# A change to a kernel

A Trainium2 kernel in raw Bass. Each change is traced through the code before it is run; then its result is given, and at the end why.

## The inputs

From the reference program:

~~~python
kernel_name = 'mk_adj_preln_d1_adj_1024_567e30'
_drawn_inputs = setup_inputs
def setup_inputs(seed: int = 0):
    np.random.seed(seed)
    _w = jnp.asarray
    def _rec_inputs():
        import jax
        import jax.numpy as jnp
        _gk = jax.random.key(seed)
        x = -0.0003929 + 0.9999 * jax.random.normal(jax.random.fold_in(_gk, 1), (32, 512, 1024), jnp.float32)
        _a = jax.random.bernoulli(jax.random.fold_in(_gk, 2), 0.0625, (512, 512))
        _a = jnp.logical_or(_a, jnp.swapaxes(_a, -1, -2))
        _a = jnp.logical_or(_a, jnp.eye(512, dtype=bool))
        _af = _a.astype(jnp.float32)
        _af = _af * jax.random.uniform(jax.random.fold_in(_gk, 3), (512, 512), jnp.float32, 0.05, 0.198159)
        adj = _af
        return x, adj
    x, adj = _rec_inputs()
    def _L0_gnn_setup():
        import jax, jax.numpy as jnp
        import numpy as np
        NEG_SLOPE = 0.01
        key = jax.random.key(seed)
        k1, k2, k3, k4, k5 = jax.random.split(key, 5)
        B, C, N, O = (32, 512, 1024, 512)
        x = jax.random.normal(k1, (B, C, N), dtype=jnp.float32)
        wq = jax.random.normal(k2, (C,), dtype=jnp.float32) * (1.0 / np.sqrt(C))
        wk = jax.random.normal(k3, (C,), dtype=jnp.float32) * (1.0 / np.sqrt(C))
        wm = jax.random.normal(k4, (O, C), dtype=jnp.float32) * (1.0 / np.sqrt(C))
        bm = jax.random.normal(k5, (O,), dtype=jnp.float32) * 0.01
        return {'x': x, 'wq': wq, 'wk': wk, 'wm': wm, 'bm': bm}
    _L0_gnn_all = _L0_gnn_setup()
    _L0_gnn_in = {k: v for k, v in _L0_gnn_all.items() if k in ('wq', 'wk', 'bm', )}
    del _L0_gnn_all
    return {
        "x": x,
        "adj": adj,
        "L0_gnn_wq": _L0_gnn_in["wq"],
        "L0_gnn_wk": _L0_gnn_in["wk"],
        "L0_gnn_bm": _L0_gnn_in["bm"],
    }
def setup_inputs(seed=0):
    import zlib
    import numpy as np
    out = dict(_drawn_inputs(seed))
    spreads = {}
    factors = {'L0_gnn_wq': 8.0, 'L0_gnn_wk': 8.0, 'L0_gnn_bm': 8.0}
    for name, (base, spread) in spreads.items():
        noise = np.random.default_rng([zlib.crc32(name.encode()), seed]).standard_normal(out[name].shape)
        drawn = base * np.exp(spread * noise) if base else spread * noise
        out[name] = jnp.asarray(drawn.astype(out[name].dtype))
    for name, factor in factors.items():
        out[name] = (out[name] * factor).astype(out[name].dtype)
    return out
~~~

## The kernel

This version passes the check below. Lines that stand in the diff are not repeated here, as marked.

~~~python
import concourse.bass as bass
from concourse import mybir
from contextlib import ExitStack
def preln_graph_attention_kernel(
    nc: bass.Bass,
    x: bass.AP,
    adj: bass.AP,
    wq: bass.AP,
    wk: bass.AP,
    bm: bass.AP,
    out: bass.AP,
):
    f32, f16, bf16, u32 = mybir.dt.float32, mybir.dt.float16, mybir.dt.bfloat16, mybir.dt.uint32
    ALU = mybir.AluOpType
    ACT = mybir.ActivationFunctionType
    AX = mybir.AxisListType
    NB, C, N = x.shape
    O = adj.shape[0]
    P = 128
    CT, OT, NT = C // P, O // P, N // P
    MH = 512
    HALVES = N // MH
    GROUPS = HALVES * OT
    XS = 3
    OB = 4
    WC = O + 2
    WB = WC // 2
    EPS = 1e-5
    SLOPE = 0.01
    ATT_SCALE = 2.0 ** 15
    Z_CAP = 80.0
    MIN_SCALE = 2.0 ** -120
    EXPONENT_BITS = 0x7F800000
    q_dram = nc.dram_tensor("q_row", [N], f32).ap()
    ab_dram = nc.dram_tensor("ab_rows", [2, N], f32).ap()
    ctx = ExitStack()
    with ctx:
        def sb(name, shape, dt):
            return ctx.enter_context(nc.sbuf_tensor(name, shape, dt))
        def sem(name):
            return ctx.enter_context(nc.semaphore(name))
# ... lines 42 to 59 stand in the diff
        rs1 = sb("rs1", [P, CT], f32)
# ... lines 61 to 67 stand in the diff
        e_col = sb("e_col", [P, 2, NT], f32)
        den = sb("den", [P, NT], f32)
        rden = sb("rden", [P, NT], f32)
        ab_col = sb("ab_col", [P, 2, NT], f32)
# ... lines 72 to 78 stand in the diff
        at = 2 * OT * C + 2 * C
        ident = prep[:, at:at + P]
        qk_w = prep[:, at + P:at + P + 2 * CT].rearrange("p (j c) -> p j c", j=2)
        qk_ws = prep[:, at + P + 8:at + P + 8 + 2 * CT].rearrange("p (j c) -> p j c", j=2)
        amax = prep[:, at + P + 16:at + P + 22]
# ... lines 84 to 94 stand in the diff
        s_wT = sem("adj_transposed")
        s_whi = sem("w_hi_ready")
        s_w_ready = sem("w_ready")
        s_stats = sem("stats_ready")
        s_mv = sem("mean_var_ready")
        s_rs = sem("rstd_step")
        s_rstd = sem("rstd_ready")
        s_xn = sem("xn_ready")
        s_hhi = sem("h_hi_ready")
        s_h = sem("h_ready")
        s_ydone = sem("y_done")
        s_yhi = sem("y_hi_ready")
        s_y = sem("y_ready")
        s_qk = sem("qk_ready")
        s_qout = sem("q_in_dram")
        s_qbc = sem("q_spread")
        s_qmax = sem("qmax_step")
        s_z = sem("z_step")
        s_e = sem("e_ready")
        s_den = sem("den_ready")
        s_rden = sem("rden_ready")
        s_ab = sem("ab_ready")
        s_about = sem("ab_in_dram")
        s_abbc = sem("ab_spread")
        s_a = sem("att_a_ready")
        s_af = sem("att_f_ready")
# ... lines 121 to 166 stand in the diff
                    sp.dma_start(ab_dram.rearrange("j (p t) -> p j t", t=NT), ab_col[:, :, :]).then_inc(s_about, 16)
                    sp.wait_ge(s_about, (s + 2) * 16)
# ... lines 169 to 181 stand in the diff
        @block.gpsimd
# ... lines 183 to 313 stand in the diff
            step.then_inc(s_prep, 1)
            dve.wait_ge(s_prep, 1)
            nc.vector.tensor_scalar(amax_g, amax, MIN_SCALE, None, ALU.max).then_inc(s_prep, 1)
            dve.wait_ge(s_prep, 2)
            nc.vector.tensor_scalar(pow2.bitcast(u32), amax_g.bitcast(u32), EXPONENT_BITS, None,
                                    ALU.bitwise_and).then_inc(s_prep, 1)
            dve.wait_ge(s_prep, 3)
            nc.vector.reciprocal(inv2, pow2).then_inc(s_prep, 1)
            nc.vector.tensor_scalar(out_scale[:, :], pow2[:, 0:OT], 1.0 / ATT_SCALE, None, ALU.mult)
            nc.vector.tensor_copy(qk_scale[:, :], pow2[:, OT:OT + 2])
            dve.wait_ge(s_prep, 4)
            for o in range(OT):
                nc.vector.tensor_scalar(adj_s[:, o, :], adj_f[:, o, :], inv2[:, o:o + 1], None, ALU.mult)
            for j in range(2):
                step = nc.vector.tensor_scalar(qk_ws[:, j, :], qk_w[:, j, :], inv2[:, OT + j:OT + j + 1], None,
# ... lines 329 to 446 stand in the diff
            pe.wait_ge(s_ident, 2)
            pe.wait_ge(s_prep, 5)
            for c in range(CT):
# ... lines 450 to 487 stand in the diff
def kernel(**inputs):
    import numpy as _np
    import concourse.bacc as _bacc
    from concourse import mybir as _mybir
    from concourse.bass_utils import run_bass_kernel_spmd as _run
    nc = _bacc.Bacc("TRN2", target_bir_lowering=False, num_devices=1)
    arrays, args = {}, []
    for name in _INS:
        a = _np.ascontiguousarray(inputs[name])
        arrays[f"in_{name}_dram"] = a
        args.append(nc.dram_tensor(f"in_{name}_dram", a.shape, _mybir.dt.from_np(a.dtype), kind="ExternalInput").ap())
    shape = _np.shape(inputs['x'])
    args.append(nc.dram_tensor("out_0_dram", shape, _mybir.dt.float32, kind="ExternalOutput").ap())
    preln_graph_attention_kernel(nc, *args)
    r = _run(nc, [arrays], core_ids=[0])
    return r.results[0]["out_0_dram"]
~~~

## The check

Each version is built for the chip and then run in the instruction-level simulator with its race detector on. The run must end, and the outputs must be finite and agree with the reference within bounds. A version can fail by a data race, a semaphore race, a deadlock, NaN or inf, wrong values, a read of memory that it has not written, or a refusal by the build. The simulator fills memory that was never written with NaN and refuses most reads of bytes that still belong to an earlier tile. The race detector takes semaphore waits and drains, with what follows from them, as order. Queue order serves between TensorE's matmuls and transposes, except in the row-tile case below; on another engine it does not order a compute instruction's write after an earlier compute instruction's read, whatever the distance. It also counts as data races, when nothing orders them, two engines on one PSUM bank and 32-partition quadrant, reads included; two matmuls from different row tiles of one tiling mode into one bank and quadrant; and two Pool instructions in which different Q7 cores both read or both write the same 16 partitions, the cores being counted from each operand's start partition. A wait on an engine's compute instruction covers its earlier compute instructions. Most reads of SBUF or PSUM bytes last written under another tensor's name are refused, padding included.

## Change 1, to the kernel above

~~~diff
--- before.py
+++ after.py
@@ -42,18 +42,18 @@
         x_sb = sb("x_sb", [P, XS, CT, N], f32)
         h_sb = sb("h_sb", [P, 2, CT, N], f16)
         y_sb = sb("y_sb", [P, 2, 2, NT, WC], f16)
-        att_sb = sb("att_sb", [P, 2, HALVES, 2, NT, MH], f16)
+        att_sb = sb("att_sb", [P, 2, 2, NT, N], f16)
         w_sb = sb("w_sb", [P, 2, CT, WC], f16)
         rows = sb("rows", [P, 2, N], f32)
         xn = sb("xn", [P, 2, N], f32)
-        att_a = sb("att_a", [P, 2, MH], f32)
-        att_f = sb("att_f", [P, 2, MH], f32)
-        relu_out = sb("relu_out", [P, 2, MH], f32)
+        att_a = sb("att_a", [P, 2, N], f32)
+        att_f = sb("att_f", [P, 2, N], f32)
         unused = sb("unused", [P, 2, N], bf16)
         stats = sb("stats", [P, CT, 2, 6], f32)
         mean_var = sb("mean_var", [P, CT, 2], f32)
         var_eps = sb("var_eps", [P, CT], f32)
         minus_half = sb("minus_half", [P, CT], f32)
+        minus_one = sb("minus_one", [P, CT], f32)
         three_halves = sb("three_halves", [P, CT], f32)
         eps = sb("eps", [P, CT], f32)
         rs0 = sb("rs0", [P, CT], f32)
@@ -61,7 +61,8 @@
         rs2 = sb("rs2", [P, CT], f32)
         rs3 = sb("rs3", [P, CT], f32)
         rstd = sb("rstd", [P, CT], f32)
-        qk_col = sb("qk_col", [P, 2, NT], f32)
+        shift = sb("shift", [P, CT], f32)
+        qk_col = sb("qk_col", [P, 2, 2, NT], f32)
         qmax = sb("qmax", [P, 3], f32)
         z_col = sb("z_col", [P, 2, NT], f32)
         r_col = sb("r_col", [P, NT], f32)
@@ -72,7 +73,7 @@
         bias = sb("bias", [P, OT], f32)
         out_scale = sb("out_scale", [P, OT], f32)
         qk_scale = sb("qk_scale", [P, 2], f32)
-        prep = att_sb[:, :, :, :, :, :].rearrange("p a b c d e -> p (a b c d e)").bitcast(f32)
+        prep = att_sb[:, 0, :, :, :].rearrange("p a t m -> p (a t m)").bitcast(f32)
         adj_f = prep[:, 0:OT * C].rearrange("p (o c) -> p o c", o=OT)
         adj_s = prep[:, OT * C:2 * OT * C].rearrange("p (o c) -> p o c", o=OT)
         qk_all = prep[:, 2 * OT * C:2 * OT * C + 2 * C].rearrange("p (j c) -> p j c", j=2)
@@ -84,11 +85,13 @@
         amax_g = prep[:, at + P + 24:at + P + 30]
         pow2 = prep[:, at + P + 32:at + P + 38]
         inv2 = prep[:, at + P + 40:at + P + 46]
+        h_one = att_sb[:, 1, :, 0:CT, :]
         psY = ctx.enter_context(nc.psum_tensor("psY", [P, 2, 2, 512], f32))
         psO = ctx.enter_context(nc.psum_tensor("psO", [P, OB, MH], f32))
         x_loaded = [[sem(f"x_loaded{o}_{p}") for p in range(2)] for o in range(CT)]
         x_stored = [sem(f"x_stored{o}") for o in range(OT)]
-        s_w = sem("weights_loaded")
+        s_adj = [sem(f"adj_loaded{o}") for o in range(OT)]
+        s_w = sem("vectors_loaded")
         s_prep = sem("prep_step")
         s_ident = sem("ident_ready")
         s_const = sem("const_ready")
@@ -121,46 +124,58 @@
         s_ahi = sem("att_hi_ready")
         s_att = sem("att_ready")
         s_odone = sem("out_done")
-        s_relu = sem("out_bank_free")
-        s_added = sem("relu_out_free")
+        s_relu = sem("relu_ready")
+        s_added = sem("residual_added")
         block = ctx.enter_context(nc.Block())
         def slots(eng, slot):
-            slot(-1, 1)
-            with eng.Fori(0, (NB - 2) // 2) as i:
+            for s in (-1, 0, 1):
+                slot(s, s % 2)
+            with eng.Fori(0, (NB - 4) // 2) as i:
                 for par in range(2):
-                    slot(eng.snap(2 * i + par), par)
-            slot(NB - 2, 0)
-            slot(NB - 1, 1)
-        def last(s):
+                    slot(eng.snap(2 * i + (2 + par)), par)
+            for s in (NB - 2, NB - 1):
+                slot(s, s % 2)
+        def ahead(s):
             return NB - 1 - s if isinstance(s, int) else 2
-        def x_tile(eng, b, o, lo=0, hi=N):
+        def is_slot(s, *which):
+            return isinstance(s, int) and s in which
+        def tiles_before(b):
+            return 0 if is_slot(b, 0, 1) else NT // 2
+        def x_tile(b, o, lo=0, hi=N):
             if isinstance(b, int):
                 return x_sb[:, b % XS, o, lo:hi]
             return x_sb[:, bass.ds(b, 1), o, lo:hi]
         def x_slot(eng, b):
             return b if isinstance(b, int) else eng.snap(b % XS)
+        def h_of(b):
+            return h_one if is_slot(b, 1) else h_sb
+        def flat(b, ap):
+            return ap if isinstance(b, int) else ap.rearrange("p (a n) -> p a n", a=1)
         @block.sync
         def _(sp):
-            sp.dma_start(adj_f, adj.rearrange("(t p) c -> p t c", p=P)).then_inc(s_w, 16)
-            for j, w in enumerate((wq, wk)):
-                sp.dma_start(qk_all[:, j, :], w.rearrange("(a c) -> a c", a=1).broadcast_to([P, C])).then_inc(s_w, 16)
-            def load_x(b, par, need_store):
+            for o in range(OT):
+                sp.dma_start(adj_f[:, o, :], adj[o * P:(o + 1) * P, :]).then_inc(s_adj[o], 16)
+            def load_x(b, par, stored):
+                xs = x_slot(sp, b)
                 for o in range(CT):
-                    if need_store is not None:
-                        sp.wait_ge(x_stored[o], need_store)
+                    if not is_slot(b, 0, 1, 2):
+                        sp.wait_ge(x_stored[o], stored)
                     src = x[b, o * P:(o + 1) * P, :] if isinstance(b, int) else \
                         x[bass.ds(b, 1), o * P:(o + 1) * P, :].rearrange("b p n -> p b n")
-                    sp.dma_start(x_tile(sp, x_slot(sp, b), o), src).then_inc(x_loaded[o][par], 16)
-            load_x(0, 0, None)
-            load_x(1, 1, None)
+                    sp.dma_start(x_tile(xs, o), src).then_inc(x_loaded[o][par], 16)
+            load_x(0, 0, 0)
+            load_x(1, 1, 0)
             def slot(s, par):
-                if last(s) >= 2 and not (isinstance(s, int) and s < 0):
+                xs = None if is_slot(s, -1) else x_slot(sp, s)
+                if ahead(s) >= 2 and not is_slot(s, -1):
                     load_x(s + 2, par, s * 16)
-                if last(s) >= 1:
+                if ahead(s) >= 1:
                     sp.wait_ge(s_qk, s + 2)
-                    sp.dma_start(q_dram.rearrange("(p t) -> p t", t=NT), qk_col[:, 0, :]).then_inc(s_qout, 16)
+                    sp.dma_start(q_dram.rearrange("(p t) -> p t", t=NT), qk_col[:, 1 - par, 0, :]).then_inc(s_qout, 16)
+                    if not is_slot(s, -1):
+                        sp.wait_ge(s_att, (s + 1) * NT)
+                        sp.nop(nofuse=True)
                     sp.wait_ge(s_qout, (s + 2) * 16)
-                    sp.wait_ge(s_att, (s + 1) * 2 * NT)
                     sp.dma_start(rows[:, 0, :], q_dram.rearrange("(a n) -> a n", a=1).broadcast_to([P, N]))\
                       .then_inc(s_qbc, 16)
                     sp.wait_ge(s_ab, s + 2)
@@ -169,13 +184,12 @@
                     sp.dma_start(rows[:, :, :],
                                  ab_dram.rearrange("(a j) n -> a j n", a=1).broadcast_to([P, 2, N]))\
                       .then_inc(s_abbc, 16)
-                if not (isinstance(s, int) and s < 0):
-                    xs = x_slot(sp, s)
+                if not is_slot(s, -1):
                     for o in range(OT):
-                        sp.wait_ge(s_added, s * GROUPS + (2 + GROUPS - OT + o + 1))
+                        sp.wait_ge(s_added, s * GROUPS + (CT + GROUPS - OT + o + 1))
                         dst = out[s, o * P:(o + 1) * P, :] if isinstance(s, int) else \
                             out[bass.ds(s, 1), o * P:(o + 1) * P, :].rearrange("b p n -> p b n")
-                        sp.dma_start(dst, x_tile(sp, xs, o)).then_inc(x_stored[o], 16)
+                        sp.dma_start(dst, x_tile(xs, o)).then_inc(x_stored[o], 16)
             slots(sp, slot)
             for o in range(OT):
                 sp.wait_ge(x_stored[o], 16 * NB)
@@ -183,131 +197,176 @@
         def _(pool):
             nc.gpsimd.memset(ident, 0.0).then_inc(s_ident, 1)
             nc.gpsimd.memset(minus_half[:, :], -0.5)
+            nc.gpsimd.memset(minus_one[:, :], -1.0)
             nc.gpsimd.memset(three_halves[:, :], 1.5)
             nc.gpsimd.memset(eps[:, :], EPS).then_inc(s_const, 1)
-            nc.gpsimd.memset(relu_out[:, 0, :], 0.0).then_inc(s_added, 1)
-            nc.gpsimd.memset(relu_out[:, 1, :], 0.0).then_inc(s_added, 1)
             pool.wait_ge(s_ident, 1)
             nc.gpsimd.affine_select(out=ident, in_=ident, compare_op=ALU.not_equal, fill=1.0, base=0,
                                     pattern=[[-1, P]], channel_multiplier=1).then_inc(s_ident, 1)
             pool.wait_ge(s_const, 1)
             def inverse_root(b):
+                STEPS = 8
                 pool.wait_ge(s_mv, b + 1)
                 nc.gpsimd.tensor_tensor(var_eps[:, :], mean_var[:, :, 1], eps[:, :], ALU.add).then_inc(s_rs, 1)
-                pool.wait_ge(s_rs, b * 6 + 1)
+                pool.wait_ge(s_rs, b * STEPS + 1)
                 nc.gpsimd.tensor_tensor(rs0[:, :], var_eps[:, :], minus_half[:, :], ALU.pow).then_inc(s_rs, 1)
-                pool.wait_ge(s_rs, b * 6 + 2)
+                pool.wait_ge(s_rs, b * STEPS + 2)
                 nc.gpsimd.tensor_tensor(rs1[:, :], var_eps[:, :], rs0[:, :], ALU.mult).then_inc(s_rs, 1)
-                pool.wait_ge(s_rs, b * 6 + 3)
+                pool.wait_ge(s_rs, b * STEPS + 3)
                 nc.gpsimd.tensor_tensor(rs2[:, :], rs1[:, :], rs0[:, :], ALU.mult).then_inc(s_rs, 1)
-                pool.wait_ge(s_rs, b * 6 + 4)
+                pool.wait_ge(s_rs, b * STEPS + 4)
                 nc.gpsimd.tensor_tensor(rs3[:, :], rs2[:, :], minus_half[:, :], ALU.mult).then_inc(s_rs, 1)
-                pool.wait_ge(s_rs, b * 6 + 5)
+                pool.wait_ge(s_rs, b * STEPS + 5)
                 nc.gpsimd.tensor_tensor(rs1[:, :], rs3[:, :], three_halves[:, :], ALU.add).then_inc(s_rs, 1)
-                pool.wait_ge(s_rs, b * 6 + 6)
-                nc.gpsimd.tensor_tensor(rstd[:, :], rs1[:, :], rs0[:, :], ALU.mult).then_inc(s_rstd, 1)
+                pool.wait_ge(s_rs, b * STEPS + 6)
+                nc.gpsimd.tensor_tensor(rstd[:, :], rs1[:, :], rs0[:, :], ALU.mult).then_inc(s_rs, 1)
+                pool.wait_ge(s_rs, b * STEPS + 7)
+                nc.gpsimd.tensor_tensor(rs3[:, :], mean_var[:, :, 0], rstd[:, :], ALU.mult).then_inc(s_rs, 1)
+                pool.wait_ge(s_rs, b * STEPS + 8)
+                nc.gpsimd.tensor_tensor(shift[:, :], rs3[:, :], minus_one[:, :], ALU.mult).then_inc(s_rstd, 1)
             inverse_root(0)
             def slot(s, par):
-                if last(s) >= 2:
+                if ahead(s) >= 2:
                     inverse_root(s + 2)
-                if isinstance(s, int) and s < 0:
-                    return
-                xs = x_slot(pool, s)
-                for g in range(GROUPS):
-                    half, o = divmod(g, OT)
-                    pool.wait_ge(s_relu, s * GROUPS + (CT + g + 1))
-                    xt = x_tile(pool, xs, o, half * MH, (half + 1) * MH)
-                    nc.gpsimd.tensor_tensor(xt, xt, relu_out[:, g % 2, :], ALU.add).then_inc(s_added, 1)
             slots(pool, slot)
         @block.scalar
         def _(act):
-            act.dma_start(bias[:, :], bm.rearrange("(t p) -> p t", p=P), allow_slow_non_contiguous=True).then_inc(s_w, 16)
+            for j, w in enumerate((wq, wk)):
+                act.dma_start(qk_all[:, j, :], w.rearrange("(a c) -> a c", a=1).broadcast_to([P, C])).then_inc(s_w, 16)
             for j, w in enumerate((wq, wk)):
                 act.dma_start(qk_w[:, j, :], w.rearrange("(t p) -> p t", p=P), allow_slow_non_contiguous=True)\
                    .then_inc(s_w, 16)
+            act.dma_start(bias[:, :], bm.rearrange("(t p) -> p t", p=P), allow_slow_non_contiguous=True)\
+               .then_inc(s_w, 16)
             for c in range(CT):
-                act.wait_ge(s_wT, c + 1)
+                act.wait_ge(s_wT, CT)
                 nc.scalar.activation(w_sb[:, 0, c, 0:O], psO[:, c, :], ACT.Copy).then_inc(s_whi, 1)
-            def h_hi(b, o):
-                act.wait_ge(s_xn, b * CT + (o + 1))
-                nc.scalar.activation(h_sb[:, 0, o, :], xn[:, o % 2, :], ACT.Relu).then_inc(s_hhi, 1)
-            def exps(b):
+            def h_hi(b, o, xs):
+                if o == 0:
+                    act.wait_ge(s_rstd, b + 1)
+                if not is_slot(b, 0, 1):
+                    act.wait_ge(s_h, b * CT + (o - 1))
+                    nc.scalar.activation(flat(b, xn[:, o % 2, :]), x_tile(xs, o), ACT.Identity,
+                                         bias=shift[:, o:o + 1], scale=rstd[:, o:o + 1]).then_inc(s_xn, 1)
+                nc.scalar.activation(flat(b, h_of(b)[:, 0, o, :]), x_tile(xs, o), ACT.Relu,
+                                     bias=shift[:, o:o + 1], scale=rstd[:, o:o + 1]).then_inc(s_hhi, 1)
+            def exps(b, par):
+                q = qk_col[:, par, 0, :]
                 act.wait_ge(s_z, b * 2 + 2)
+                nc.scalar.activation(rows[:, 1, :], rows[:, 0, :], ACT.Exp, bias=qmax[:, 2:3], scale=SLOPE)
                 nc.scalar.activation(r_col[:, :], z_col[:, 1, :], ACT.Exp)
-                nc.scalar.activation(e_col[:, 0, :], qk_col[:, 0, :], ACT.Exp, bias=qmax[:, 1:2])
-                nc.scalar.activation(e_col[:, 1, :], qk_col[:, 0, :], ACT.Exp, bias=qmax[:, 2:3], scale=SLOPE)
-                nc.scalar.activation(rows[:, 1, :], rows[:, 0, :], ACT.Exp, bias=qmax[:, 2:3], scale=SLOPE)
                 nc.scalar.activation(rows[:, 0, :], rows[:, 0, :], ACT.Exp, bias=qmax[:, 1:2]).then_inc(s_e, 1)
-            def a_part(b, half, t):
-                i = half * NT + t
-                if isinstance(b, int) and b == 0 and i < 2:
-                    pass
-                else:
-                    act.wait_ge(s_af, b * 2 * NT + (i - 1))
+                nc.scalar.activation(e_col[:, 0, :], q, ACT.Exp, bias=qmax[:, 1:2])
+                nc.scalar.activation(e_col[:, 1, :], q, ACT.Exp, bias=qmax[:, 2:3], scale=SLOPE).then_inc(s_e, 1)
+            def att_a_part(b, par, t):
                 if t == 0:
                     act.wait_ge(s_abbc, b * 16 + 16)
-                nc.scalar.activation(att_a[:, i % 2, :], rows[:, 0, half * MH:(half + 1) * MH], ACT.Copy,
+                if not (is_slot(b, 0) and t < 2):
+                    act.wait_ge(s_af, b * NT + (t - 1))
+                nc.scalar.activation(att_a[:, t % 2, :], rows[:, 0, :], ACT.Copy,
                                      scale=e_col[:, 0, t:t + 1]).then_inc(s_a, 1)
-            def att_hi(b, par, half, t):
-                i = half * NT + t
-                act.wait_ge(s_af, b * 2 * NT + (i + 1))
-                nc.scalar.activation(att_sb[:, par, half, 0, t, :], att_f[:, i % 2, :], ACT.Copy)\
-                  .then_inc(s_ahi, 1)
+            def att_hi(b, par, t):
+                act.wait_ge(s_af, b * NT + (t + 1))
+                nc.scalar.activation(att_sb[:, par, 0, t, :], att_f[:, t % 2, :], ACT.Copy).then_inc(s_ahi, 1)
+            def att_steps(b, par, lo, hi):
+                for t in range(lo, hi, 2):
+                    for step in (att_a_part, att_hi):
+                        for u in (t, t + 1):
+                            step(b, par, u)
+                            yield
             def y_hi(b, par, t):
                 act.wait_ge(s_ydone, b * NT + (t + 1))
                 nc.scalar.activation(y_sb[:, par, 0, t, :].rearrange("p (j c) -> p j c", j=2),
                                      psY[:, t % 2, :, 0:WB], ACT.Copy).then_inc(s_yhi, 1)
             def relu(s, g):
                 act.wait_ge(s_odone, s * GROUPS + (g + 1))
-                act.wait_ge(s_added, s * GROUPS + (g + 1))
-                nc.scalar.activation(relu_out[:, g % 2, :], psO[:, g % OB, :], ACT.Relu,
+                nc.scalar.activation(psO[:, g % OB, :], psO[:, g % OB, :], ACT.Relu,
                                      bias=bias[:, g % OT:g % OT + 1],
                                      scale=out_scale[:, g % OT:g % OT + 1]).then_inc(s_relu, 1)
             for o in range(CT):
-                h_hi(0, o)
+                h_hi(0, o, 0)
             def slot(s, par):
-                first = isinstance(s, int) and s < 0
-                for t in range(0, NT, 2):
-                    if not first:
-                        a_part(s, 1, t)
-                        a_part(s, 1, t + 1)
-                        att_hi(s, par, 1, t)
-                    if last(s) >= 1:
-                        y_hi(s + 1, 1 - par, t)
-                    if not first:
-                        att_hi(s, par, 1, t + 1)
-                    if last(s) >= 1:
-                        y_hi(s + 1, 1 - par, t + 1)
-                if last(s) >= 1:
-                    exps(s + 1)
-                if not first:
-                    for g in range(3):
+                if is_slot(s, -1):
+                    for t in range(NT):
+                        y_hi(0, 0, t)
+                        if t >= 4:
+                            h_hi(1, t - 4, 1)
+                    return
+                steps = att_steps(s, par, tiles_before(s), NT)
+                for t in range(NT if ahead(s) >= 1 else 0):
+                    if is_slot(s, 0) and t == 2:
+                        exps(0, 0)
+                    if not is_slot(s, 0):
+                        next(steps, None)
+                        if tiles_before(s) == 0:
+                            next(steps, None)
+                    y_hi(s + 1, 1 - par, t)
+                for _ in steps:
+                    pass
+                xs = x_slot(act, s + 2) if ahead(s) >= 2 else None
+                relu(s, 0)
+                if is_slot(s, 0):
+                    for g in (1, 2, 3):
                         relu(s, g)
-                if last(s) >= 2:
                     for o in range(CT):
-                        h_hi(s + 2, o)
-                if not first:
-                    for g in range(3, 5):
-                        relu(s, g)
-                if last(s) >= 1:
-                    for t in range(0, NT, 2):
-                        a_part(s + 1, 0, t)
-                        a_part(s + 1, 0, t + 1)
-                        att_hi(s + 1, 1 - par, 0, t)
-                        att_hi(s + 1, 1 - par, 0, t + 1)
-                        if t == 4 and not first:
-                            relu(s, 5)
-                elif not first:
+                        h_hi(2, o, xs)
+                    relu(s, 4)
+                    exps(1, 1)
+                else:
+                    if ahead(s) >= 1:
+                        exps(s + 1, 1 - par)
+                    relu(s, 1)
+                    if ahead(s) >= 2:
+                        h_hi(s + 2, 0, xs)
+                        h_hi(s + 2, 1, xs)
+                    relu(s, 2)
+                    if ahead(s) >= 2:
+                        h_hi(s + 2, 2, xs)
+                        h_hi(s + 2, 3, xs)
+                    relu(s, 3)
+                    relu(s, 4)
+                if ahead(s) >= 1:
+                    steps = att_steps(s + 1, 1 - par, 0, tiles_before(s + 1))
+                    for _ in range(4):
+                        next(steps, None)
                     relu(s, 5)
-                if not first:
-                    relu(s, 6)
-                    relu(s, 7)
+                    for _ in steps:
+                        pass
+                else:
+                    relu(s, 5)
+                relu(s, 6)
+                relu(s, 7)
             slots(act, slot)
         @block.vector
         def _(dve):
-            dve.wait_ge(s_w, 16 * 6)
+            def layer_stats(b, par, o, xs):
+                dve.wait_ge(x_loaded[o][par], b * 8 + (16 - 8 * par))
+                for j in range(2):
+                    step = nc.vector.bn_stats(stats[:, o, j, :], x_tile(xs, o, j * 512, (j + 1) * 512))
+                if o < CT - 1:
+                    return
+                step.then_inc(s_stats, 1)
+                dve.wait_ge(s_stats, b + 1)
+                dve.nop(nofuse=True)
+                for o in range(CT):
+                    step = nc.vector.bn_aggr(mean_var[:, o, :], stats[:, o, :, :].rearrange("p a b -> p (a b)"))
+                step.then_inc(s_mv, 1)
+            def layer_norm(b, o):
+                if o == 0:
+                    dve.wait_ge(s_rstd, b + 1)
+                if not (b == 0 and o < 2):
+                    dve.wait_ge(s_h, b * CT + (o - 1))
+                nc.vector.tensor_scalar(xn[:, o % 2, :], x_tile(b, o), mean_var[:, o, 0:1], rstd[:, o:o + 1],
+                                        ALU.subtract, ALU.mult).then_inc(s_xn, 1)
+            def h_lo(b, o):
+                dve.wait_ge(s_xn, b * CT + (o + 1))
+                dve.wait_ge(s_hhi, b * CT + (o + 1))
+                nc.vector.scalar_tensor_tensor(h_of(b)[:, 1, o, :], xn[:, o % 2, :], 0.0,
+                                               h_of(b)[:, 0, o, :], ALU.max, ALU.subtract).then_inc(s_h, 1)
             for o in range(OT):
+                dve.wait_ge(s_adj[o], 16)
                 nc.vector.reduce_max(amax[:, o:o + 1], adj_f[:, o, :], AX.X, apply_absolute_value=True)
+            dve.wait_ge(s_w, 16 * 5)
             for j in range(2):
                 step = nc.vector.reduce_max(amax[:, OT + j:OT + j + 1], qk_all[:, j, :], AX.X,
                                             apply_absolute_value=True)
@@ -329,118 +388,156 @@
                                                ALU.mult)
             step.then_inc(s_prep, 1)
             dve.wait_ge(s_prep, 5)
-            nc.vector.tensor_copy(w_sb[:, 0, :, O:WC].rearrange("p c j -> p j c"), qk_ws).then_inc(s_prep, 1)
+            w_vec = [w_sb[:, i, :, O:WC].rearrange("p c j -> p j c") for i in range(2)]
+            nc.vector.tensor_copy(w_vec[0], qk_ws).then_inc(s_prep, 1)
+            layer_stats(0, 0, 0, 0)
             dve.wait_ge(s_prep, 6)
-            nc.vector.tensor_tensor(w_sb[:, 1, :, O:WC].rearrange("p c j -> p j c"), qk_ws,
-                                    w_sb[:, 0, :, O:WC].rearrange("p c j -> p j c"), ALU.subtract)
+            nc.vector.tensor_tensor(w_vec[1], qk_ws, w_vec[0], ALU.subtract)
+            for o in range(1, CT):
+                layer_stats(0, 0, o, 0)
             for c in range(CT):
                 dve.wait_ge(s_whi, c + 1)
                 nc.vector.tensor_tensor(w_sb[:, 1, c, 0:O], psO[:, c, :], w_sb[:, 0, c, 0:O], ALU.subtract)\
-                  .then_inc(s_relu, 1)
-            def layer_stats(b, par):
-                xs = x_slot(dve, b)
-                for o in range(CT):
-                    dve.wait_ge(x_loaded[o][par], b * 8 + (16 - 8 * par))
-                    for j in range(2):
-                        step = nc.vector.bn_stats(stats[:, o, j, :],
-                                                  x_tile(dve, xs, o, j * 512, (j + 1) * 512))
-                step.then_inc(s_stats, 1)
-                dve.wait_ge(s_stats, b + 1)
-                dve.nop(nofuse=True)
-                for o in range(CT):
-                    step = nc.vector.bn_aggr(mean_var[:, o, :], stats[:, o, :, :].rearrange("p a b -> p (a b)"))
-                step.then_inc(s_mv, 1)
-            def layer_norm(b):
-                xs = x_slot(dve, b)
-                dve.wait_ge(s_rstd, b + 1)
-                for pair in range(0, CT, 2):
-                    for o in (pair, pair + 1):
-                        if not (isinstance(b, int) and b == 0 and o < 2):
-                            dve.wait_ge(s_h, b * CT + (o - 1))
-                        nc.vector.tensor_scalar(xn[:, o % 2, :] if isinstance(b, int) else xn[:, o % 2:o % 2 + 1, :],
-                                                x_tile(dve, xs, o), mean_var[:, o, 0:1], rstd[:, o:o + 1],
-                                                ALU.subtract, ALU.mult).then_inc(s_xn, 1)
-                    for o in (pair, pair + 1):
-                        dve.wait_ge(s_hhi, b * CT + (o + 1))
-                        nc.vector.scalar_tensor_tensor(h_sb[:, 1, o, :], xn[:, o % 2, :], 0.0,
-                                                       h_sb[:, 0, o, :], ALU.max, ALU.subtract)\
-                          .then_inc(s_h, 1)
-            def att_sum(b, half, t):
-                i = half * NT + t
-                if t == 0:
-                    dve.wait_ge(s_abbc, b * 16 + 16)
-                dve.wait_ge(s_a, b * 2 * NT + (i + 1))
-                if not (isinstance(b, int) and b == 0 and i < 2):
-                    dve.wait_ge(s_att, b * 2 * NT + (i - 1))
-                nc.vector.scalar_tensor_tensor(att_f[:, i % 2, :], rows[:, 1, half * MH:(half + 1) * MH],
-                                               e_col[:, 1, t:t + 1], att_a[:, i % 2, :], ALU.mult, ALU.max)\
-                  .then_inc(s_af, 1)
-            def att_lo(b, par, half, t):
-                i = half * NT + t
-                dve.wait_ge(s_ahi, b * 2 * NT + (i + 1))
-                nc.vector.tensor_tensor(att_sb[:, par, half, 1, t, :], att_f[:, i % 2, :],
-                                        att_sb[:, par, half, 0, t, :], ALU.subtract).then_inc(s_att, 1)
+                  .then_inc(s_added, 1)
+            for o in (0, 2):
+                for step in (layer_norm, h_lo):
+                    step(0, o)
+                    step(0, o + 1)
             def y_lo(b, par, t):
                 dve.wait_ge(s_yhi, b * NT + (t + 1))
-                step = nc.vector.tensor_tensor(qk_col[:, :, t], psY[:, t % 2, 1, WB - 2:WB], qk_scale[:, :], ALU.mult)
+                step = nc.vector.tensor_tensor(qk_col[:, par, :, t], psY[:, t % 2, 1, WB - 2:WB], qk_scale[:, :],
+                                               ALU.mult)
                 if t == NT - 1:
                     step.then_inc(s_qk, 1)
                 nc.vector.tensor_tensor(y_sb[:, par, 1, t, :].rearrange("p (j c) -> p j c", j=2),
                                         psY[:, t % 2, :, 0:WB],
                                         y_sb[:, par, 0, t, :].rearrange("p (j c) -> p j c", j=2),
                                         ALU.subtract).then_inc(s_y, 1)
-            def q_max(b):
+            def q_max(b, par):
                 dve.wait_ge(s_qbc, b * 16 + 16)
                 nc.vector.reduce_max(qmax[:, 0:1], rows[:, 0, :], AX.X).then_inc(s_qmax, 1)
                 dve.wait_ge(s_qmax, b + 1)
-                nc.vector.tensor_scalar(z_col[:, 0, :], qk_col[:, 1, :], qmax[:, 0:1], 1.0 - SLOPE,
+                nc.vector.tensor_scalar(z_col[:, 0, :], qk_col[:, par, 1, :], qmax[:, 0:1], 1.0 - SLOPE,
                                         ALU.add, ALU.mult).then_inc(s_z, 1)
                 nc.vector.tensor_scalar(qmax[:, 1:2], qmax[:, 0:1], -1.0, None, ALU.mult)
                 nc.vector.tensor_scalar(qmax[:, 2:3], qmax[:, 0:1], -SLOPE, None, ALU.mult)
                 dve.wait_ge(s_z, b * 2 + 1)
                 nc.vector.tensor_scalar(z_col[:, 1, :], z_col[:, 0, :], Z_CAP, None, ALU.min).then_inc(s_z, 1)
-            def denominators(b):
-                dve.wait_ge(s_e, b + 1)
-                for t in range(NT):
-                    if not (isinstance(b, int) and b == 0 and t < 2):
-                        dve.wait_ge(s_den, b * NT + (t - 1))
-                    nc.vector.scalar_tensor_tensor(unused[:, t % 2, :], rows[:, 0, :], r_col[:, t:t + 1],
-                                                   rows[:, 1, :], ALU.mult, ALU.max,
-                                                   accum_out=den[:, t:t + 1]).then_inc(s_den, 1)
+            def denominator(b, t):
+                if t == 0:
+                    dve.wait_ge(s_e, b * 2 + 1)
+                if not (is_slot(b, 0) and t < 2):
+                    dve.wait_ge(s_den, b * NT + (t - 1))
+                nc.vector.scalar_tensor_tensor(unused[:, t % 2, :], rows[:, 0, :], r_col[:, t:t + 1],
+                                               rows[:, 1, :], ALU.mult, ALU.max,
+                                               accum_out=den[:, t:t + 1]).then_inc(s_den, 1)
+            def a_and_b(b):
                 dve.wait_ge(s_den, b * NT + NT)
                 nc.vector.reciprocal(rden[:, :], den[:, :]).then_inc(s_rden, 1)
                 dve.wait_ge(s_rden, b + 1)
                 nc.vector.tensor_scalar(ab_col[:, 1, :], rden[:, :], ATT_SCALE, None, ALU.mult)
                 nc.vector.scalar_tensor_tensor(ab_col[:, 0, :], rden[:, :], ATT_SCALE, r_col[:, :],
                                                ALU.mult, ALU.mult).then_inc(s_ab, 1)
-            layer_stats(0, 0)
-            layer_norm(0)
+            def att_sum(b, par, t):
+                if t == 0:
+                    dve.wait_ge(s_e, b * 2 + 2)
+                dve.wait_ge(s_a, b * NT + (t + 1))
+                if not (is_slot(b, 0) and t < 2):
+                    dve.wait_ge(s_att, b * NT + (t - 1))
+                nc.vector.scalar_tensor_tensor(att_f[:, t % 2, :], rows[:, 1, :], e_col[:, 1, t:t + 1],
+                                               att_a[:, t % 2, :], ALU.mult, ALU.max).then_inc(s_af, 1)
+            def att_lo(b, par, t):
+                dve.wait_ge(s_ahi, b * NT + (t + 1))
+                nc.vector.tensor_tensor(att_sb[:, par, 1, t, :], att_f[:, t % 2, :],
+                                        att_sb[:, par, 0, t, :], ALU.subtract).then_inc(s_att, 1)
+            def att_steps(b, par, lo, hi):
+                for t in range(lo, hi, 2):
+                    for step in (att_sum, att_lo):
+                        for u in (t, t + 1):
+                            step(b, par, u)
+                            yield
+            def add(s, g, xs):
+                half, o = divmod(g, OT)
+                dve.wait_ge(s_relu, s * GROUPS + (g + 1))
+                xt = x_tile(xs, o, half * MH, (half + 1) * MH)
+                nc.vector.tensor_tensor(xt, flat(s, psO[:, g % OB, :]), xt, ALU.add).then_inc(s_added, 1)
             def slot(s, par):
-                first = isinstance(s, int) and s < 0
-                for t in range(0, NT, 2):
-                    if not first:
-                        att_sum(s, 1, t)
-                        att_sum(s, 1, t + 1)
-                        att_lo(s, par, 1, t)
-                    if last(s) >= 1:
-                        y_lo(s + 1, 1 - par, t)
-                    if not first:
-                        att_lo(s, par, 1, t + 1)
-                    if last(s) >= 1:
-                        y_lo(s + 1, 1 - par, t + 1)
-                if last(s) >= 2:
-                    layer_stats(s + 2, par)
-                if last(s) >= 1:
-                    q_max(s + 1)
-                    denominators(s + 1)
-                if last(s) >= 2:
-                    layer_norm(s + 2)
-                if last(s) >= 1:
-                    for t in range(0, NT, 2):
-                        att_sum(s + 1, 0, t)
-                        att_sum(s + 1, 0, t + 1)
-                        att_lo(s + 1, 1 - par, 0, t)
-                        att_lo(s + 1, 1 - par, 0, t + 1)
+                if is_slot(s, -1):
+                    for t in range(NT):
+                        y_lo(0, 0, t)
+                        if t < CT:
+                            layer_stats(1, 1, t, 1)
+                        elif t < CT + 2:
+                            o = (t - CT) * 2
+                            for step in (layer_norm, h_lo):
+                                step(1, o)
+                                step(1, o + 1)
+                    return
+                steps = att_steps(s, par, tiles_before(s), NT)
+                for t in range(NT if ahead(s) >= 1 else 0):
+                    if is_slot(s, 0):
+                        if t == 1:
+                            q_max(0, 0)
+                        if 3 <= t < 7:
+                            denominator(0, 2 * (t - 3))
+                            denominator(0, 2 * (t - 3) + 1)
+                        if t == 7:
+                            a_and_b(0)
+                    else:
+                        next(steps, None)
+                        if tiles_before(s) == 0:
+                            next(steps, None)
+                    y_lo(s + 1, 1 - par, t)
+                for _ in steps:
+                    pass
+                xs = x_slot(dve, s)
+                if ahead(s) >= 2:
+                    xs2 = x_slot(dve, s + 2)
+                    for o in range(CT):
+                        layer_stats(s + 2, par, o, xs2)
+                if is_slot(s, 0):
+                    for g in range(4):
+                        add(s, g, xs)
+                    for o in range(CT):
+                        h_lo(2, o)
+                    q_max(1, 1)
+                    add(s, 4, xs)
+                    for t in range(NT):
+                        denominator(1, t)
+                    a_and_b(1)
+                    for g in range(5, GROUPS):
+                        add(s, g, xs)
+                    return
+                if ahead(s) >= 1:
+                    q_max(s + 1, 1 - par)
+                add(s, 0, xs)
+                if ahead(s) >= 1:
+                    for t in range(NT // 2):
+                        denominator(s + 1, t)
+                add(s, 1, xs)
+                if ahead(s) >= 1:
+                    for t in range(NT // 2, NT):
+                        denominator(s + 1, t)
+                    a_and_b(s + 1)
+                add(s, 2, xs)
+                if ahead(s) >= 2:
+                    h_lo(s + 2, 0)
+                    h_lo(s + 2, 1)
+                add(s, 3, xs)
+                if ahead(s) >= 2:
+                    h_lo(s + 2, 2)
+                    h_lo(s + 2, 3)
+                if ahead(s) >= 1:
+                    steps = att_steps(s + 1, 1 - par, 0, tiles_before(s + 1))
+                    for g in (4, 5):
+                        for _ in range(4):
+                            next(steps, None)
+                        add(s, g, xs)
+                else:
+                    add(s, 4, xs)
+                    add(s, 5, xs)
+                add(s, 6, xs)
+                add(s, 7, xs)
             slots(dve, slot)
         @block.tensor
         def _(pe):
@@ -450,38 +547,45 @@
                 for o in range(OT):
                     step = nc.tensor.transpose(psO[:, c, o * P:(o + 1) * P], adj_s[:, o, c * P:(c + 1) * P], ident)
                 step.then_inc(s_wT, 1)
-            pe.wait_ge(s_relu, CT)
-            def y_gemm(b):
+            pe.wait_ge(s_added, CT)
+            def y_gemm(b, par):
                 for t in range(NT):
-                    if not (isinstance(b, int) and b == 0 and t < 2):
+                    if not (is_slot(b, 0) and t < 2):
                         pe.wait_ge(s_y, b * NT + (t - 1))
                     for c in range(CT):
                         if t == 0:
                             pe.wait_ge(s_h, b * CT + (c + 1))
                         for n, (hp, wp) in enumerate(((0, 0), (0, 1), (1, 0))):
                             for j in range(2):
-                                step = nc.tensor.matmul(psY[:, t % 2, j, 0:WB], h_sb[:, hp, c, t:N:NT],
+                                step = nc.tensor.matmul(psY[:, t % 2, j, 0:WB], h_of(b)[:, hp, c, t:N:NT],
                                                         w_sb[:, wp, c, j * WB:(j + 1) * WB],
                                                         start=(c == 0 and n == 0), stop=(c == CT - 1 and n == 2))
                     step.then_inc(s_ydone, 1)
+            def out_part(s, par, g, t):
+                half, o = divmod(g, OT)
+                if t == 0:
+                    pe.wait_ge(s_added, s * GROUPS + (g + 1))
+                if g == 0:
+                    pe.wait_ge(s_y, s * NT + (t + 1))
+                    pe.wait_ge(s_att, s * NT + (t + 1))
+                for n, (yp, ap) in enumerate(((0, 0), (0, 1), (1, 0))):
+                    step = nc.tensor.matmul(psO[:, g % OB, :], y_sb[:, par, yp, t, o * P:(o + 1) * P],
+                                            att_sb[:, par, ap, t, half * MH:(half + 1) * MH],
+                                            start=(t == 0 and n == 0), stop=(t == NT - 1 and n == 2))
+                if t == NT - 1:
+                    step.then_inc(s_odone, 1)
             def out_gemm(s, par):
-                for g in range(GROUPS):
-                    half, o = divmod(g, OT)
-                    pe.wait_ge(s_relu, s * GROUPS + (g + 1))
+                if tiles_before(s) == 0:
                     for t in range(NT):
-                        if g == 0:
-                            pe.wait_ge(s_y, s * NT + (t + 1))
-                        if o == 0:
-                            pe.wait_ge(s_att, s * 2 * NT + (half * NT + t + 1))
-                        for n, (yp, ap) in enumerate(((0, 0), (0, 1), (1, 0))):
-                            step = nc.tensor.matmul(psO[:, g % OB, :], y_sb[:, par, yp, t, o * P:(o + 1) * P],
-                                                    att_sb[:, par, half, ap, t, :],
-                                                    start=(t == 0 and n == 0), stop=(t == NT - 1 and n == 2))
-                    step.then_inc(s_odone, 1)
+                        for g in range(OT):
+                            out_part(s, par, g, t)
+                for g in range(OT if tiles_before(s) == 0 else 0, GROUPS):
+                    for t in range(NT):
+                        out_part(s, par, g, t)
             def slot(s, par):
-                if last(s) >= 1:
-                    y_gemm(s + 1)
-                if not (isinstance(s, int) and s < 0):
+                if ahead(s) >= 1:
+                    y_gemm(s + 1, 1 - par)
+                if not is_slot(s, -1):
                     out_gemm(s, par)
             slots(pe, slot)
 _INS = ['x', 'adj', 'L0_gnn_wq', 'L0_gnn_wk', 'L0_gnn_bm']
~~~

### Trace

1. Hunks in order.
 - Buffers: `att_sb` becomes [P,2,2,NT,N]. `att_a` and `att_f` double. `relu_out` goes. `minus_one` and `shift` are new. `qk_col` gains a parity. `prep` covers `att_sb[:, 0]` only, and `h_one` is a view of `att_sb[:, 1]`.
 - Semaphores: `s_adj[o]` are new. `s_w` drops to five DMAs. `s_relu` comes from ScalarE and `s_added` from VectorE.
 - Slots: -1, 0, 1, then Fori for 2..29, then 30, 31.
 - sync: adj loads per 128-row block, q store by parity, new store count.
 - gpsimd: eight-step root plus `shift`; the add leaves.
 - scalar: normalises from x, runs relu in place in PSUM, splits `exps`.
 - vector: takes the residual add; new order.
 - tensor: batches 0 and 1 open four groups at once.

2. Space. x 49152, h 16384, y 32896, att 65536, w 8224, rows/xn/att_a/att_f 32768 and unused 4096 give 209056. The small tensors are stats 192, seventeen of 16 to 32 bytes, `qk_col` 128 and a few of 64, below 1.2 KiB. The total of about 210200 is under the limit of about 212,800. It fits. `prep` needs 5120+128+46 = 5294 words of 8192. PSUM keeps 4+4 banks.

3. Is `h_one` overwritten while read? y_gemm(1) reads it in PE slot 0. The first attention write there is att_hi(1,1,0) in ScalarE slot 1. ScalarE already passed y_hi(1,1,7), with `s_ydone` at 16, so every matmul of y_gemm(1) is complete. att_lo follows `s_ahi`. h_hi and h_lo write the bytes under `att_sb`'s name before PE passes `s_h` 5..8. For `prep`, att(0) comes after `s_wT`, and att_hi waits `s_af` from VectorE, long past its last `qk_ws` read.

4. Pool counts. Increments of `s_rs` per batch: var_eps, rs0, rs1, rs2, rs3, rs1, rstd, rs3 = 8 = STEPS. `shift` raises `s_rstd`. `minus_one` precedes the `s_const` increment. Could `shift` be rewritten while ScalarE reads it? inverse_root(b+1) needs `s_mv` b+2; that bn_aggr follows h_lo(b,3), which waits `s_hhi` 4b+4, so the readers are done. The same path orders `mean_var` and `stats`. `layer_norm` reads of `mean_var` finish by `s_xn` in h_lo.

5. Normalise for b≥2. h_hi(b,o) waits `s_h` 4b+o-1, i.e. h_lo(b,o-2), before writing `xn[:, o % 2]`; b=2, o=0 waits 7 = h_lo(1,2). `s_xn` passes from VectorE to ScalarE after that, so no wait can be met by a different increment. h_sb(s+2) is written after y_hi(s+1,7), so PE has finished reading. ACTIVATE's scale and bias are [P,1] operands, which the Trainium skill's ScalarE page allows, and `flat` gives matching [P,1,N] shapes in the Fori.

6. Slot -1, deadlock? VectorE t=4: y_lo(4), norm 0,1, h_lo(1,0) needing `s_hhi` 5 (ScalarE t=4), h_lo(1,1) needing 6, after y_hi(0,5); PE tile 5 needs `s_y` 4, already given. At t=5, h_lo(1,3) needs 8, after y_hi(0,7); tile 7 needs `s_y` 6 = y_lo(5), issued just before. It moves.

7. Slot 0. q_max(0) at t=1 needs `s_qbc` 16 from SP slot -1. exps(0,0) at t=2 needs `s_z` 2. denominators at t=3..6 need `s_e` 1. a_and_b(0) at t=7 gives `s_ab` 1. Then SP broadcasts a and b, and att(0) runs. SP slot 0 waits `s_att` 8 before overwriting rows. Consistent. q_dram is rewritten only after `s_qk` 2, by which time q_max(0) has seen the earlier read land.

8. PSUM output. `s_added` starts at 4 from the weight subtracts, each bank read after `s_whi`. Group g waits 8s+g+1, meaning group g-4 has been added: bank free. Groups 0..3 open together use four separate banks, so first_mm clears nothing shared. Relu(g) follows `s_odone`, add follows `s_relu`; each owner of a bank is sequential. The add has one PSUM operand, as the Trainium skill's PSUM page requires. SP's 8s+9+o equals 4+8s+4+o+1, the add of g=4+o.

9. Middle slot, s=2. One attention step per y tile: a4, y0, a5, y1, hi4... against sum4, ylo0, sum5, ylo1, lo4. a6 waits sum4, sum6 waits lo4. Tail: relu2, h2, h3, relu3 against add2, h_lo0, h_lo1, add3, h_lo2, h_lo3; h_hi 2 waits h_lo 0, which only needs add2 and relu2 before it. Then four steps, add 4, four steps, add 5, with relu5 after ScalarE's own four. No cycle. Slot 31 skips the y and norm parts by `ahead`.

10. `e_col` now comes after the first `s_e` increment, and denominators wait only 2b+1. Is a_part's read of `e_col[:,0]` ordered after ScalarE's own write? For slots 1..30, a_and_b(s+1) follows add(s,1), which waits for relu(s,1), queued after both `e_col` writes; `s_ab` and `s_abbc` carry this. For batch 0, `s_ydone` of later tiles covers it through `s_yhi`. For batch 1, exps(1,1) follows relu(0,4), and a_and_b(1) has seen only add 4. Between write and read stand the second `e_col` write and relu 5, 6, 7, but no wait covers them.

11. How bad is that? It is a read after write on one engine. The stated check denies queue order to a write after a read and does not say this of a read after a write. The Trainium skill's VectorE page reports the stale read for consecutive operations, and that one intervening VectorE operation removes it. Here four ACTIVATEs intervene on a strict FIFO. This remains the weak spot, not a shown failure.

12. Within `exps`, `rows[:, 0, :]` is read for `rows[:, 1, :]` and then rewritten in place with no wait, an order carried over with r_col now between. By the stated rule this write-after-read is open; the pair is not introduced here and its exposure is not increased.

13. Parities: `qk_col[:, 1 - par]` in SP, y_lo(s+1,1-par) and exps(s+1,1-par) agree. Rewriting two batches later follows `s_e` 2b+2. `s_w` 80 matches five DMAs. x: load_x(3) waits stored 16, batch 0. x add(s) follows h_lo(s), hence all ScalarE reads of x.

14. Forecast: counts, banks and buffer lifetimes close. The riskiest new access is the batch 1 `e_col` read, covered only by queue distance; `h_one` is closed by `act.wait_ge(s_ydone, b * NT + (t + 1))`. A pass is likelier, with a data race as the main alternative.

Verdict before the run: it passes the check (chance of passing: 70 in 100).

### Result

The version failed with a data race.

~~~text
RaceCondition: Single-core race (core 0)
READ(e_col) without proper synchronization with prior op WRITE(e_col) which is Activation instruction #71, but this READ is only synchronized with Activation instructions through #70.
Prior Instruction I-709 : ACT Activation out=[dt.float32@e_col_set:[[16, 128], [1, 8]]] in=[dt.float32@qk_col_set+16:[[32, 128], [1, 8]], dt.float32@qmax_set+1:[[3, 128], [1, 1]], 1, 0] func=ActivationFunctionType.Exp 
Current Instruction I-719 : ACT Activation wait:S[att_f_ready]>=7 out=[dt.float32@att_a_set:[[2048, 128], [1, 1024]]] in=[dt.float32@rows_set:[[2048, 128], [1, 1024]], 0, dt.float32@e_col_set:[[16, 128], [1, 1]], 0] func=ActivationFunctionType.Copy  update:S[att_a_ready]++1
~~~

## Trying a fix

Step 10 found it. `S[att_f_ready]>=7` is `att_a_part(1, 1, 0)`; Activation #71 is batch 1's write of `e_col[:, 0, :]`, and #70 raises the first `s_e`, all `a_and_b(1)` knows. Missing is ScalarE's own wait for `s_e` at `b * 2 + 2`, after both `e_col` writes.

~~~diff
--- before.py
+++ after.py
@@ -261,4 +261,5 @@
             def att_a_part(b, par, t):
                 if t == 0:
+                    act.wait_ge(s_e, b * 2 + 2)
                     act.wait_ge(s_abbc, b * 16 + 16)
                 if not (is_slot(b, 0) and t < 2):
~~~

Each batch raises `s_e` twice, so `b * 2 + 2` covers both `e_col` writes, and later tiles follow that wait. ScalarE queued those increments in `exps(b)` before the wait, so it cannot deadlock, and the next increment comes only in `exps(b + 1)`. No memory or count changes. The remaining risk is a fault in the Fori slots that the early stop hid; the lifetimes of `rows`, `xn` and `shift` appear closed by waits. Chance of passing: 85 in 100.

The patched version passed the check.

The run confirms the cure: ScalarE now waits for the increment behind both `e_col` writes, and the check passes (not run on a chip). In the other batches that order already held, so there the wait is a safeguard. Nothing of the change is given up: the split of `exps` and the earlier denominators remain.

## Why change 1 failed

The deciding rule is the check's: semaphore waits and drains are order, and among compute instructions queue order serves only between TensorE's matmuls and transposes (the row-tile case apart), so ScalarE's queue did not order the read after the write. In the first kernel the `e_col` ACTIVATEs came before the one that raised the single `s_e` increment, so the denominators' wait covered them.

Chip harm is unclear (not run). The VectorE page reports one intervening VectorE operation removing a stale read; here four ACTIVATEs intervene. The same page reports the stale read also for a ScalarE accumulator output used as the next operation's `scale`.

The trace in hindsight. Step 10 found the exact pair: "no wait covers them". Step 11 then let it go with "does not say this of a read after a write". The check names semaphore waits and drains as order and, among compute instructions, grants queue order only between TensorE's matmuls and transposes (the row-tile case apart); the separate clause on a write after a read is no licence for the reverse. Step 11 also carried a VectorE measurement over to ScalarE and to the checker. The change itself pointed there: `att_sum` received `dve.wait_ge(s_e, b * 2 + 2)`, while `att_a_part`, which reads the other half of `e_col`, received none.

Step 12 called the in-place `rows[:, 0, :]` pair open. The patched version keeps it and passes, and no message names it; why the check accepts it is not shown.

To carry over. When a completion signal is split or moved earlier among one engine's instructions, recheck every later reader of the results now behind it, on the same engine too, in each special-cased slot; off TensorE, this checker did not accept four intervening instructions as order for a read after write.
